# Attention-to-FFN handover: residual and second layernorm moved to GpSimd, weight split and loads reordered, PE filler streams adjusted

A Trainium2 kernel in raw Bass, reviewed for correctness before it was run.

## The reference

~~~python
import numpy as np
import jax
import jax.numpy as jnp
def _softmax(x, axis=-1):
    return jax.nn.softmax(x, axis=axis)
def _gelu(x):
    return jax.nn.gelu(x, approximate=True)
def _silu(x):
    return jax.nn.silu(x)
def _sigmoid(x):
    return jax.nn.sigmoid(x)
def _layernorm(x, axis=-1, eps=1e-05):
    m = jnp.mean(x, axis=axis, keepdims=True)
    v = jnp.var(x, axis=axis, keepdims=True)
    return (x - m) / jnp.sqrt(v + eps)
def _scatter_add(tgt, idx, src, axis=0):
    return tgt.at[idx].add(src)
def _segment_sum(src, seg, n):
    return jax.ops.segment_sum(src, seg, n)
kernel_name = 'mk_sandwich_d1_jaxref_r8_9dc564'
def setup_inputs(seed: int=0):
    np.random.seed(seed)
    _w = jnp.asarray
    def _L0_attn_setup():
        import jax, jax.numpy as jnp
        import numpy as np
        D_MODEL = 128
        NHEAD = 16
        D_K = D_MODEL // NHEAD
        MAX_REL = 128
        key = jax.random.key(seed)
        ks = jax.random.split(key, 6)
        B, S = (4, 256)
        s = 1.0 / np.sqrt(D_MODEL)
        x = jax.random.normal(ks[0], (B, S, D_MODEL), dtype=jnp.float32)
        W_qkv = jax.random.normal(ks[1], (D_MODEL, 3 * D_MODEL), dtype=jnp.float32) * s
        b_qkv = jnp.zeros((3 * D_MODEL,), dtype=jnp.float32)
        W_out = jax.random.normal(ks[2], (D_MODEL, D_MODEL), dtype=jnp.float32) * s
        b_out = jnp.zeros((D_MODEL,), dtype=jnp.float32)
        rel_bias = jax.random.normal(ks[3], (2 * MAX_REL + 1, NHEAD), dtype=jnp.float32) * 0.02
        return {'x': x, 'W_qkv': W_qkv, 'b_qkv': b_qkv, 'W_out': W_out, 'b_out': b_out, 'rel_bias': rel_bias}
    _L0_attn_in = _L0_attn_setup()
    def _L0_ffn_setup():
        import jax, jax.numpy as jnp
        import numpy as np
        D_IN, D_HID = (128, 512)
        def _ternary(key, shape):
            return jax.random.randint(key, shape, -1, 2).astype(jnp.float32)
        def _tlin(x, w, s):
            return jnp.einsum('bsi,oi->bso', x, w) * s
        key = jax.random.key(seed)
        ks = jax.random.split(key, 12)
        inv = lambda fan: 1.0 / np.sqrt(fan).astype(np.float32)
        return {'x': jax.random.normal(ks[0], (4, 256, D_IN), dtype=jnp.float32), 'w1_w': _ternary(ks[1], (D_HID, D_IN)), 'w1_s': jax.random.uniform(ks[2], (D_HID,), dtype=jnp.float32) * inv(D_IN), 'w2_w': _ternary(ks[3], (D_HID, D_IN)), 'w2_s': jax.random.uniform(ks[4], (D_HID,), dtype=jnp.float32) * inv(D_IN), 'h1_w': _ternary(ks[5], (D_HID, D_HID)), 'h1_s': jax.random.uniform(ks[6], (D_HID,), dtype=jnp.float32) * inv(D_HID), 'h2_w': _ternary(ks[7], (D_HID, D_HID)), 'h2_s': jax.random.uniform(ks[8], (D_HID,), dtype=jnp.float32) * inv(D_HID), 'w3_w': _ternary(ks[9], (D_IN, D_HID)), 'w3_s': jax.random.uniform(ks[10], (D_IN,), dtype=jnp.float32) * inv(D_HID)}
    _L0_ffn_in = _L0_ffn_setup()
    _d = {'L0_attn_x': _L0_attn_in['x'], 'L0_attn_W_qkv': _L0_attn_in['W_qkv'], 'L0_attn_b_qkv': _L0_attn_in['b_qkv'], 'L0_attn_W_out': _L0_attn_in['W_out'], 'L0_attn_b_out': _L0_attn_in['b_out'], 'L0_attn_rel_bias': _L0_attn_in['rel_bias'], 'L0_ffn_w1_w': _L0_ffn_in['w1_w'], 'L0_ffn_w1_s': _L0_ffn_in['w1_s'], 'L0_ffn_w2_w': _L0_ffn_in['w2_w'], 'L0_ffn_w2_s': _L0_ffn_in['w2_s'], 'L0_ffn_h1_w': _L0_ffn_in['h1_w'], 'L0_ffn_h1_s': _L0_ffn_in['h1_s'], 'L0_ffn_h2_w': _L0_ffn_in['h2_w'], 'L0_ffn_h2_s': _L0_ffn_in['h2_s'], 'L0_ffn_w3_w': _L0_ffn_in['w3_w'], 'L0_ffn_w3_s': _L0_ffn_in['w3_s']}
    _x0 = _d['L0_attn_x']
    _d['L0_attn_x'] = jax.random.normal(jax.random.fold_in(jax.random.key(seed), 1), (8, 256, 128), dtype=_x0.dtype)
    del _x0
    return _d
def reference(L0_attn_x, L0_attn_W_qkv, L0_attn_b_qkv, L0_attn_W_out, L0_attn_b_out, L0_attn_rel_bias, L0_ffn_w1_w, L0_ffn_w1_s, L0_ffn_w2_w, L0_ffn_w2_s, L0_ffn_h1_w, L0_ffn_h1_s, L0_ffn_h2_w, L0_ffn_h2_s, L0_ffn_w3_w, L0_ffn_w3_s):
    def _L0_attn_ref(x, W_qkv, b_qkv, W_out, b_out, rel_bias):
        import jax, jax.numpy as jnp
        import numpy as np
        D_MODEL = 128
        NHEAD = 16
        D_K = D_MODEL // NHEAD
        MAX_REL = 128
        B, S, D = x.shape
        qkv = x @ W_qkv + b_qkv
        qkv = qkv.reshape(B, S, 3, NHEAD, D_K)
        q, k, v = (qkv[:, :, 0], qkv[:, :, 1], qkv[:, :, 2])
        scores = jnp.einsum('bihd,bjhd->bhij', q, k) / jnp.sqrt(jnp.float32(D_K))
        idxs = jnp.arange(S)
        rel = jnp.clip(idxs[:, None] - idxs[None, :] + MAX_REL, 0, 2 * MAX_REL)
        bias = rel_bias[rel]
        scores = scores + jnp.transpose(bias, (2, 0, 1))[None]
        attn = jax.nn.softmax(scores, axis=-1)
        out = jnp.einsum('bhij,bjhd->bihd', attn, v).reshape(B, S, D)
        return out @ W_out + b_out
    def _L0_ffn_ref(x, w1_w, w1_s, w2_w, w2_s, h1_w, h1_s, h2_w, h2_s, w3_w, w3_s):
        import jax, jax.numpy as jnp
        import numpy as np
        D_IN, D_HID = (128, 512)
        def _ternary(key, shape):
            return jax.random.randint(key, shape, -1, 2).astype(jnp.float32)
        def _tlin(x, w, s):
            return jnp.einsum('bsi,oi->bso', x, w) * s
        h = jax.nn.silu(_tlin(x, w1_w, w1_s)) * _tlin(x, w2_w, w2_s)
        h = jax.nn.gelu(_tlin(h, h1_w, h1_s), approximate=False)
        h = jax.nn.gelu(_tlin(h, h2_w, h2_s), approximate=False)
        return _tlin(h, w3_w, w3_s)
    x = L0_attn_x
    x = x + _layernorm(_L0_attn_ref(_layernorm(x, axis=-1), L0_attn_W_qkv, L0_attn_b_qkv, L0_attn_W_out, L0_attn_b_out, L0_attn_rel_bias), axis=-1)
    x = x + _layernorm(_L0_ffn_ref(_layernorm(x, axis=-1), L0_ffn_w1_w, L0_ffn_w1_s, L0_ffn_w2_w, L0_ffn_w2_s, L0_ffn_h1_w, L0_ffn_h1_s, L0_ffn_h2_w, L0_ffn_h2_s, L0_ffn_w3_w, L0_ffn_w3_s), axis=-1)
    return x
_drawn_inputs = setup_inputs
def setup_inputs(seed=0):
    import zlib
    import numpy as np
    out = dict(_drawn_inputs(seed))
    spreads = {'L0_attn_b_qkv': (0.0, 0.1), 'L0_attn_b_out': (0.0, 0.1)}
    factors = {'L0_attn_rel_bias': 7.081}
    for name, (base, spread) in spreads.items():
        noise = np.random.default_rng([zlib.crc32(name.encode()), seed]).standard_normal(out[name].shape)
        drawn = base * np.exp(spread * noise) if base else spread * noise
        out[name] = jnp.asarray(drawn.astype(out[name].dtype))
    for name, factor in factors.items():
        out[name] = (out[name] * factor).astype(out[name].dtype)
    return out
~~~

## The kernel before

This version passed the check below.

Parts that the change does not touch are left out, as marked.

~~~python
import concourse.bass as bass
from concourse import mybir
from contextlib import ExitStack
F32 = mybir.dt.float32
F32R = mybir.dt.float32r
I32 = mybir.dt.int32
AX = mybir.AxisListType
ALU = mybir.AluOpType
ACT = mybir.ActivationFunctionType
B, S, D = 8, 256, 128
H, DK = 16, 8
HID = 512
P = 128
EPS = 1e-5
TOK = B * S
NT = TOK // P
TPB = S // P
MAX_REL = 128
REL = 2 * MAX_REL + 1
WIN = P + S
EXT = WIN + P - 1
HP = P // 2
TWIN = WIN + HP
CH = 512
NCH = TOK // CH
TPC = CH // P
BPC = CH // S
NK = HID // P
PAIRS = H // 2
GROUPS = H // 4
HALF = H // 2
PARTS = 4
KROWS = PARTS * DK
VC = DK + 1
PRING = 4
RANGES = 2
RPAIRS = PAIRS // RANGES
W1, W2, W_H1, W_H2, W3 = 0, HID, 2 * HID, 2 * HID + NK * HID, 2 * HID + 2 * NK * HID
WCOLS = W3 + NK * D
WPIECE = 512
SLOTS = 4
G_SLOT, A1_SLOT, A2_SLOT = (0, 1, 2, 1), (3, 0, 0, 3), (1, 3, 2, 1)
G_HALF, A1_HALF, A2_HALF = (0, 1, 0, 1), (1, 0, 0, 1), (1, 0, 0, 1)
UNITS = ((0, 2), (2, 2), (4, 4), (8, 4), (12, 4))
NU = len(UNITS)
UNIT_OF = (0, 1, 2, 2, 3, 3, 4, 4)
SLOT_HEAD = [s + HALF * k for s in range(PAIRS) for k in range(2)]
BY_PE = ()
BY_DVE = (2, 5)
LAST_BY_PE = (6,)
LAST_BY_DVE = (1, 2, 3, 4, 5, 7)
LOW_PAIRS = BY_PE + tuple(s for s in LAST_BY_PE if s not in BY_PE)
# ... lines 53 to 63 left out
def build(nc, x, wq, wk, wv, bqk, brows, bv, wo, bo, ext, w1, s1, w2, s2, h1, h1s, h2, h2s, w3, w3s,
          ident_in, out):
    ctx = ExitStack()
    with ctx:
        def sb(name, shape, dt=F32):
            return ctx.enter_context(nc.sbuf_tensor(name, shape, dt))
        def sem(name):
            return ctx.enter_context(nc.semaphore(name))
# ... lines 72 to 143 left out
        place = [ctx.enter_context(nc.psum_tensor(f"place{i}", [P, 2, 2 * S], F32)) for i in range(3)]
        pv = ctx.enter_context(nc.psum_tensor("pv", [P, 512], F32))
        misc = ctx.enter_context(nc.psum_tensor("misc", [P, 512], F32))
        bank = [place[0][:, 0, :], place[0][:, 1, :], place[1][:, 0, :], place[1][:, 1, :],
                place[2][:, 0, :], place[2][:, 1, :], pv[:, :], misc[:, :]]
        TBANK, QBANK, KBANK, VBANK = (7, 7, 6, 7, 7), (None, 5, 6, 7, 7), (None, 4, 7, 7, 7), (6, 6, 6, 7, 7)
        T_AT, V_AT = (0, S, 0, 0, 0), (0, S, 0, 0, 0)
# ... lines 151 to 160 left out
        SHARED = PAIRS - 2
        q_dram = nc.dram_tensor("q_parts", (2, P, TOK), F32, kind="Internal").ap()
        k_dram = nc.dram_tensor("k_parts", (3, P, TOK), F32, kind="Internal").ap()
# ... lines 164 to 257 left out
        y3_set = sem("y3_set")
        y3_norm = sem("y3_norm")
        out_set = sem("out_set")
        out_done = sem("out_done")
        block = ctx.enter_context(nc.Block())
        def parts_of(slot, k):
            return ffn_parts[:, slot, 0, k, :], ffn_parts[:, slot, 1, k, :]
        LAST = NCH - 1
        ZERO_DMAS = 2
        MROW_DMAS = 2
        PARTS_OUT = 4 * 16
        SECOND_DMAS = 8
        ROW_DMAS = 8
        POST_MOMENTS = 2 * NU
        scale = float(1.0 / DK ** 0.5)
        def matrix_of(piece):
            return sum(piece * WPIECE >= at for at in (W2, W_H1, W_H2, W3))
        WPIECES = WCOLS // WPIECE
        SPLIT_AT = ((), (0,), (1,), (2, 3), (4, 5, 6), (7, 8, 9), (10,), ())
        def wait_gate_low(eng, c, k):
            eng.wait_ge((g_lo_pool, g_lo_dve)[k % 2], c * (NK // 2) + k // 2 + 1)
        def by_dve(b):
            return BY_DVE if b + 1 < B else LAST_BY_DVE
        def by_pe(b):
            return BY_PE if b + 1 < B else LAST_BY_PE
        def by_act(b):
            return tuple(s for s in range(PAIRS) if s not in by_pe(b) + by_dve(b))
        BLANKS = (0, 0, 0, 2, 6)
        def biases_by(by, b, s):
            return sum(len(by(n)) for n in range(b)) + sum(i <= s for i in by(b))
        def wait_max_place(eng, i):
            if 2 <= i < PAIRS:
                eng.wait_ge(ms_read, i - 1)
            elif i == PAIRS:
                eng.wait_ge(ms_read, PAIRS)
            elif i > PAIRS:
                eng.wait_ge(exp_done, i - PAIRS)
        def wait_score_place(eng, i):
# ... lines 296 to 299 left out
            elif i + SHARED < B * PAIRS:
                eng.wait_ge(ms_read, i + SHARED + 1)
            else:
                eng.wait_ge(exp_done, i - 2)
        def spread_weights(copy, i, halves=range(2)):
            weights = (wq_sb, wk_sb)[i][:, :]
            for half in halves:
                src = bass.AP(tensor=weights.tensor, offset=weights.offset + half * PAIRS,
                              ap=[list(weights.ap[0]), [1, PAIRS], [0, PARTS], [H, DK]])
                to = row_w[:, i, :, 64 * half:64 * half + KROWS].rearrange("p s (a d) -> p s a d", a=PARTS)
                copy(to, src).then_inc(row_w_set[i], 1)
        def load_halves(eng, s):
            eng.dma_start(raw_halves[:, s, :],
# ... lines 313 to 325 left out
        def _(sp):
            xv = x.rearrange("(t p) d -> p t d", p=P)
            def load_x(u):
                first, tiles = UNITS[u]
                sp.dma_start(xs[:, first:first + tiles, :], xv[:, first:first + tiles, :]).then_inc(x_in[u], 16)
            load_x(0)
            sp.dma_start(ident[:, :], ident_in).then_inc(ident_loaded, 16)
# ... lines 333 to 338 left out
            for half in range(2):
                to = 64 * half + KROWS
                for rows, src in ((q_rows, zeros), (k_rows, ones)):
                    sp.dma_start(rows[to:to + 1, 1, :, :].bitcast(F32), src[0:PAIRS, :].bitcast(F32)).then_inc(extra_in, 16)
            load_halves(sp, 3)
            load_halves(sp, 4)
            load_x(3)
            for s in range(5, PAIRS):
                load_halves(sp, s)
            def store_twice(dram, first, step, src, done):
                plane, row = dram.ap[0][0], dram.ap[1][0]
                at = src.ap[0][0]
                sp.dma_start(bass.AP(tensor=dram.tensor, offset=dram.offset + first * plane,
                                     ap=[[row, P], [step * plane, 2], [1, src.shape[-1]]]),
                             bass.AP(tensor=src.tensor, offset=src.offset,
                                     ap=[[at, P], [0, 2], [1, src.shape[-1]]])).then_inc(done, 16)
            def store_parts(u):
                first, tiles = UNITS[u]
# ... lines 357 to 366 left out
            def row_dmas(b, first, pairs, done):
                for half in range(2):
                    for rows, dram, second in ((q_rows, q_dram, 0), (k_rows, k_dram, 1)):
                        for n in range(2):
                            to = 64 * half + n * 2 * DK
                            src = bass.AP(tensor=dram.tensor,
                                          offset=n * second * P * TOK + (half * HALF + first) * TOK + b * S,
                                          ap=[[H * TOK, 2 * DK], [TOK, pairs], [1, S]])
                            sp.dma_start(rows[to:to + 2 * DK, b % 2, first:first + pairs, :].bitcast(F32),
                                         src).then_inc(done, 16)
            def load_rows(b, r):
                if b % BPC == 0 and r == 0:
# ... lines 379 to 386 left out
                load_table(sp, s)
            sp.wait_ge(parts_out[1], PARTS_OUT)
            row_dmas(1, 0, PAIRS, second_rows_in)
            send_mrow(sp, 0, 0)
            for s in range(PAIRS // 2, PAIRS):
                load_table(sp, s)
            load_x(4)
            store_parts(2)
            matrices = ((W1, w1), (W2, w2), (W_H1, h1), (W_H2, h2), (W3, w3))
            for b in range(B):
                send_mrow(sp, b, 1)
                if b == 1:
                    for dst, src in ((hs[:, 0, :], s1), (hs[:, 1, :], s2), (hs[:, 2, :], h1s), (hs[:, 3, :], h2s),
                                     (w3s_sb[:, :], w3s)):
                        sp.dma_start(dst, src).then_inc(scales_in, 16)
                if b == 1:
                    sp.wait_ge(table_hi_pool, PAIRS)
                    sp.wait_ge(table_lo_set, len(LOW_PAIRS))
                if 1 <= b <= len(matrices):
                    at, src = matrices[b - 1]
                    sp.dma_start(w_lo[:, at:at + src.shape[-1]], src).then_inc(ffn_w_in[b - 1], 16)
                if b + 2 < B:
                    sp.wait_ge(st_ready, b * PAIRS + RPAIRS)
                    load_rows(b + 2, 0)
                if b == 0:
                    for dst, src in ((wo_sb[:, :], wo), (bo_bc[:, :], bo.broadcast_to((P, D)))):
                        sp.dma_start(dst, src).then_inc(out_w_in, 16)
                    store_parts(3)
                if b + 1 < B:
                    send_mrow(sp, b + 1, 0)
                if b == 3:
                    store_parts(4)
                if b + 2 < B:
                    sp.wait_ge(st_ready, b * PAIRS + PAIRS)
                    load_rows(b + 2, 1)
            ov = out.rearrange("(t p) d -> p t d", p=P)
            for c in range(NCH + 1):
                first, tiles = (c * TPC, TPC) if c < LAST else (LAST * TPC + (c - LAST) * TPB, TPB)
                sp.wait_ge(out_set, c + 1)
                sp.dma_start(ov[:, first:first + tiles, :], xs[:, first:first + tiles, :]).then_inc(out_done, 16)
            sp.wait_ge(out_done, (NCH + 1) * 16)
        @block.gpsimd
        def _(pool):
            nc.gpsimd.memset(mhalf[:, :], -0.5).then_inc(const_set, 1)
            nc.gpsimd.memset(zeros_and_ones[:, :].bitcast(F32), 1.0).then_inc(ones_set, 1)
            pool.wait_ge(ones_set, 1)
            nc.gpsimd.memset(zeros[:, :].bitcast(F32), 0.0).then_inc(ones_set, 1)
            nc.gpsimd.memset(row_w, 0.0).then_inc(row_zeros, 1)
            nc.gpsimd.memset(vx[:, :, :, DK:VC], 1.0).then_inc(const_set, 1)
            pool.wait_ge(const_set, 2)
            def inv_std(n, width, at=0):
                pool.wait_ge(var_set, n)
                nc.gpsimd.tensor_tensor(rstd[:, at:at + width], mv[:, at:at + width, 1], mhalf[:, 0:width],
                                        ALU.pow).then_inc(rstd_set, 1)
            def x_inv_std(u):
                inv_std(u + 1, UNITS[u][1], UNITS[u][0])
            def table_high(s):
                pool.wait_ge(table_in[s], 16)
                nc.gpsimd.tensor_copy(table_hi[:, s, :], raw_halves[:, s, :]).then_inc(table_hi_pool, 1)
            x_inv_std(0)
            pool.wait_ge(qk_w_in[1], 16)
            pool.wait_ge(row_zeros, 1)
            spread_weights(nc.gpsimd.tensor_copy, 1)
            x_inv_std(1)
            table_high(0)
            table_high(1)
            x_inv_std(2)
            for s in range(2, 6):
                table_high(s)
            x_inv_std(3)
            pool.wait_ge(xn_set, 4)
            table_high(6)
            table_high(7)
            def table_low(s):
                i = LOW_PAIRS.index(s)
                pool.wait_ge(table_hi_pool, s + 1)
                nc.gpsimd.tensor_tensor(table_lo[:, i, :], raw_halves[:, s, :], table_hi[:, s, :].bitcast(F32),
                                        ALU.subtract).then_inc(table_lo_set, 1)
            for s in LOW_PAIRS:
                table_low(s)
            x_inv_std(4)
            def split_weights(piece):
                pool.wait_ge(ffn_w_in[matrix_of(piece)], 16)
                if piece * WPIECE < 4 * CH:
                    pool.wait_ge(parts_out[3], PARTS_OUT)
                elif piece * WPIECE < 8 * CH:
                    pool.wait_ge(parts_out[4], PARTS_OUT)
                if piece == 0:
                    pool.wait_ge(xnT_ready, NU)
                    nc.gpsimd.memset(w_low_all_0, 1.0).then_inc(w_low_all_0_set, 1)
                if piece + 1 == WPIECES:
                    pool.wait_ge(w_low_all_0_set, piece + 1)
                cols = slice(piece * WPIECE, (piece + 1) * WPIECE)
                nc.gpsimd.tensor_copy(w_hi[:, cols], w_lo[:, cols]).then_inc(w_hi_set, 1)
                pool.wait_ge(w_hi_set, piece + 1)
                nc.gpsimd.tensor_tensor(w_lo[:, cols], w_lo[:, cols], w_hi[:, cols].bitcast(F32),
                                        ALU.subtract).then_inc(w_lo_set, 1)
                pool.wait_ge(w_lo_set, piece + 1)
                pool.wait_ge(w_low_all_0_set, piece + 1)
                last = piece + 1 == WPIECES
                if last:
                    pool.wait_ge(v_ready, NU)
                is_0 = xT[:, :] if last else w_hi[:, WCOLS - WPIECE:WCOLS]
                nc.gpsimd.tensor_scalar(is_0, w_lo[:, cols], 0.0, None, ALU.is_equal).then_inc(w_low_is_0_set, 1)
                pool.wait_ge(w_low_is_0_set, piece + 1)
                nc.gpsimd.tensor_tensor(w_low_all_0, w_low_all_0, is_0 if last else is_0.bitcast(F32),
                                        ALU.mult).then_inc(w_low_all_0_set, 1)
            for b in range(B):
                if b > 0:
                    inv_std((b - 1) * 2 + NU + 1, TPB)
                    inv_std((b - 1) * 2 + NU + 2, TPB)
                    pool.wait_ge(z_set, b)
                for piece in SPLIT_AT[b]:
                    split_weights(piece)
            def gate_parts(c):
                for k in range(0, NK, 2):
                    pool.wait_ge(gate_set, c * NK + k + 1)
                    hi, lo = parts_of(G_SLOT[c], k)
                    nc.gpsimd.tensor_copy(hi, act_f[:, G_HALF[c], k, :]).then_inc(g_hi_pool, 1)
                    pool.wait_ge(g_hi_pool, c * (NK // 2) + k // 2 + 1)
                    nc.gpsimd.tensor_tensor(lo, act_f[:, G_HALF[c], k, :], hi.bitcast(F32),
                                            ALU.subtract).then_inc(g_lo_pool, 1)
            gate_parts(0)
            gate_parts(1)
            gate_parts(2)
            inv_std((B - 1) * 2 + NU + 1, TPB)
            inv_std((B - 1) * 2 + NU + 2, TPB)
            gate_parts(3)
            for c in range(LAST):
                inv_std(c + NU + 2 * B + 1, TPC)
            for half in range(2):
                inv_std(LAST + half + NU + 2 * B + 1, TPB, LAST * TPC + half * TPB)
        @block.vector
        def _(dve):
            nc.vector.memset(blank[:, :].bitcast(F32), 0.0).then_inc(blank_set, 1)
            def moments(src, tiles, base, at=0):
                for t in range(tiles):
                    last = nc.vector.bn_stats(stats[:, t, :], src(t))
                last.then_inc(dve_order, 1)
                dve.wait_ge(dve_order, base + 1)
                for t in range(tiles):
                    last = nc.vector.bn_aggr(mv[:, at + t, :], stats[:, t, :])
                last.then_inc(dve_order, 1)
                dve.wait_ge(dve_order, base + 2)
                var = mv[:, at:at + tiles, 1]
                nc.vector.tensor_scalar(var, var, EPS, None, ALU.add).then_inc(var_set, 1)
            def normalize(dst, src, t, at=0):
                return nc.vector.tensor_scalar(dst, src, mv[:, at + t, 0:1], rstd[:, at + t:at + t + 1],
                                               ALU.subtract, ALU.mult)
            def x_moments(u):
                first, tiles = UNITS[u]
                dve.wait_ge(x_in[u], 16)
                moments(lambda t: xs[:, first + t, :], tiles, u * 2, first)
            def x_normalize(u):
                first, tiles = UNITS[u]
                dve.wait_ge(rstd_set, u + 1)
                if u >= 3:
                    dve.wait_ge(xnT_ready, 2 if u == 3 else 4)
                for t in range(tiles):
                    last = normalize(x_norm[u][:, t, :], xs[:, first + t, :], t, first)
                last.then_inc(xn_set, 1)
            def q_and_k_low(u, i):
                dve.wait_ge(qk_hi_set, (u - 1) * 2 + (i + 1))
                src = bank[(QBANK, KBANK)[i][u]][:, 0:UNITS[u][1] * P].rearrange("p (b n) -> p b n", n=S)
                nc.vector.scalar_tensor_tensor(
                    out=qk_lo[u][:, i, :].rearrange("p (b n) -> p b n", n=S),
                    in0=reverse_rows(src) if i == 0 else src, scalar=bq_sb[:, i:i + 1],
                    in1=qk_hi[u][:, i, :].bitcast(F32).rearrange("p (b n) -> p b n", n=S),
                    op0=ALU.add, op1=ALU.subtract).then_inc(qk_lo_set, 1)
            def keep_v(u):
                first, tiles = UNITS[u]
# ... lines 558 to 561 left out
                nc.vector.tensor_tensor(
                    vx[:, first:first + tiles, :, 0:DK],
                    bank[VBANK[u]][:, V_AT[u]:V_AT[u] + tiles * P].rearrange("p (t h d) -> p t h d", t=tiles, h=H),
                    bv_bc[:, :].rearrange("p (o h d) -> p o h d", o=1, h=H).broadcast_to((P, tiles, H, DK)),
                    ALU.add).then_inc(v_set, 1)
            x_moments(0)
            dve.wait_ge(qk_w_in[0], 16)
            nc.vector.tensor_scalar(wq_sb[:, :], wq_sb[:, :], scale, None, ALU.mult).then_inc(bq_scaled, 1)
            x_normalize(0)
            dve.wait_ge(row_zeros, 1)
# ... lines 572 to 575 left out
            nc.vector.tensor_scalar(brows_sb[:, 0, 0:PAIRS], brows_sb[:, 0, 0:PAIRS], scale, None,
                                    ALU.mult).then_inc(brows_scaled, 1)
            dve.wait_ge(brows_scaled, 1)
            nc.vector.tensor_tensor(low_bias[:, :, :], brows_sb[:, :, 0:PAIRS],
                                    brows_sb[:, :, PAIRS:PAIRS + 1].broadcast_to((P, 2, PAIRS)),
                                    ALU.mult).then_inc(low_bias_set, 1)
            dve.wait_ge(ident_loaded, 16)
            nc.vector.tensor_scalar(minus_ident[:, :], ident[:, :], -1.0, None, ALU.mult).then_inc(minus_set, 1)
            x_normalize(1)
            dve.wait_ge(qk_w_in[2], 16)
            nc.vector.tensor_scalar(bq_sb[:, 0:1], bq_sb[:, 0:1], scale, None, ALU.mult).then_inc(bq_scaled, 1)
            dve.wait_ge(blank_set, 1)
            nc.vector.tensor_copy(ident_wide[:, 0:2 * HP], blank[:, :]).then_inc(identr_set, 1)
            nc.vector.tensor_copy(ident_wide[:, 2 * HP:3 * HP], blank[:, 0:HP]).then_inc(identr_set, 1)
            dve.wait_ge(identr_set, 1)
            for half in range(2):
# ... lines 592 to 597 left out
            def maxima(b, s):
                dve.wait_ge(ms_ready, b * PAIRS + s + 1)
                nc.vector.tensor_reduce(
                    mx[:, s // RPAIRS, :, :, s % RPAIRS].rearrange("p i k -> p k i"),
                    max_tile(b * PAIRS + s)[:, :, :].rearrange("p k (i n) -> p k i n", i=TPB),
                    AX.X, ALU.max, negate=True).then_inc(ms_read, 1)
            def write_bias(i):
                wait_score_place(dve, i)
                dve.wait_ge(raw_in[i % PAIRS], 16)
                nc.vector.tensor_copy(score_tile(i)[:, :, :].rearrange("p k (j n) -> p k j n", j=2),
                                      pair_windows(raw[:, :, :], i % PAIRS)).then_inc(bias_set_dve, 1)
            base = POST_MOMENTS
            def weigh(b, it):
                dve.wait_ge(o_ready, b * TPB + it + 1)
                heads = misc[:, :].rearrange("p (h c) -> p h c", h=H)
                n = b * 6 + base + 1 + it
                nc.vector.reciprocal(rsum[:, :], heads[:, :, DK]).then_inc(dve_order, 1)
                dve.wait_ge(dve_order, n)
                nc.vector.tensor_tensor(
                    on[:, it, :].rearrange("p (h d) -> p h d", h=H), heads[:, :, 0:DK],
                    rsum[:, :].rearrange("p (h o) -> p h o", o=1).broadcast_to((P, H, DK)),
                    ALU.mult).then_inc(on_set, 1)
            def attn_moments(b):
                dve.wait_ge(y_ready, b + 1)
                if b == 0:
                    dve.wait_ge(out_w_in, 32)
                nc.vector.tensor_tensor(y[:, :, :], misc[:, 0:TPB * D].rearrange("p (t d) -> p t d", t=TPB),
                                        bo_bc[:, :].rearrange("p (o d) -> p o d", o=1).broadcast_to((P, TPB, D)),
                                        ALU.add).then_inc(y_read, 1)
                dve.wait_ge(y_read, b + 1)
                moments(lambda t: y[:, t, :], TPB, b * 6 + base + 2)
            def residual(b):
                dve.wait_ge(rstd_set, b * 2 + NU + 1)
                for t in range(TPB):
                    last = normalize(y[:, t, :], y[:, t, :], t)
                last.then_inc(y_norm, 1)
                dve.wait_ge(y_norm, b + 1)
                xb = xs[:, TPB * b:TPB * b + TPB, :]
                nc.vector.tensor_tensor(xb, xb, y[:, :, :], ALU.add).then_inc(x1_set, 1)
                dve.wait_ge(x1_set, b + 1)
                moments(lambda t: xs[:, b * TPB + t, :], TPB, b * 6 + base + 4)
            def second_norm(b):
                dve.wait_ge(rstd_set, b * 2 + NU + 2)
                if b > 1:
                    dve.wait_ge(zT_ready, b - 1)
                for t in range(TPB):
                    last = normalize(z[b][:, t, :], xs[:, b * TPB + t, :], t)
                last.then_inc(z_set, 1)
            def z_low(b):
                dve.wait_ge(z_hi_set, b + 1)
                tok = slice(b * S, (b + 1) * S)
                nc.vector.tensor_tensor(z_parts[:, 1, tok], misc[:, 0:S], z_parts[:, 0, tok].bitcast(F32),
                                        ALU.subtract).then_inc(z_lo_set, 1)
            for s in range(PAIRS):
                maxima(0, s)
                if s == 0:
                    x_normalize(2)
                    keep_v(0)
# ... lines 656 to 665 left out
            def largest_low():
                dve.wait_ge(w_low_all_0_set, WPIECES + 1)
                nc.vector.tensor_reduce(w_low_top[:, :], w_low_all_0, AX.X, ALU.min).then_inc(w_low_top_set, 1)
                dve.wait_ge(w_low_top_set, 1)
# ... lines 670 to 674 left out
            for s in range(2):
                if s in BY_DVE:
                    dve.wait_ge(raw_in[s], 16)
                    write_bias(s)
            for b in range(B - 1):
                for s in range(PAIRS):
                    maxima(b + 1, s)
                    if s + 2 in by_dve(b):
                        if b == 0:
                            dve.wait_ge(raw_in[s + 2], 16)
                        write_bias(b * PAIRS + s + 2)
                    elif (s + 2) % PAIRS < 2 and (s + 2) % PAIRS in BY_DVE and b + 2 < B:
                        write_bias(b * PAIRS + s + 2)
                    if b == 0:
                        if s in (2, 3):
                            q_and_k_low(3, s - 2)
                        if s == 4:
                            keep_v(3)
                        if s == 6:
                            x_moments(4)
                        if s == 7:
                            x_normalize(4)
                    if b > 0:
                        if s in (1, 2):
                            weigh(b - 1, s - 1)
                        if s == 4:
                            attn_moments(b - 1)
                        if s == 5:
                            residual(b - 1)
                        if s == 6:
                            if b in (2, 3):
                                q_and_k_low(4, b - 2)
                            if b == 4:
                                keep_v(4)
                            if b + 2 == B:
                                z_low(b - 2)
                            second_norm(b - 1)
                        if s == 7:
                            if b + 2 == B:
                                write_bias((b + 1) * PAIRS + 1)
                            elif b > 1:
                                z_low(b - 2)
            first = (B - 1) * PAIRS
            write_bias(first + 2)
            weigh(B - 2, 0)
            write_bias(first + 3)
            write_bias(first + 4)
            write_bias(first + 5)
            weigh(B - 2, 1)
            largest_low()
            write_bias(first + 7)
            attn_moments(B - 2)
            any_low()
            residual(B - 2)
            z_low(B - 3)
            second_norm(B - 2)
            base3 = base + 6 * B
            def layer_low(c, i, tiles=range(NK)):
                slot, half = ((A1_SLOT, A1_HALF), (A2_SLOT, A2_HALF))[i]
                for k in tiles:
                    dve.wait_ge((a1_hi_set, a2_hi_set)[i], c * NK + (k + 1))
                    hi, lo = parts_of(slot[c], k)
                    nc.vector.tensor_tensor(lo, act_f[:, half[c], k, :], hi.bitcast(F32),
                                            ALU.subtract).then_inc((a1_lo_set, a2_lo_set)[i], 1)
            dve.wait_ge(scales_in, 80)
            def gate_product(c, k):
                dve.wait_ge(silu_done, c * NK + (k + 1))
                if c == 2:
                    wait_gate_low(dve, 0, k)
                elif c == 3:
                    dve.wait_ge(a2_lo_set, k + 1)
                nc.vector.scalar_tensor_tensor(
                    out=act_f[:, G_HALF[c], k, :], in0=bank[gate_banks(c, k)[1]], scalar=hs[:, 1, k:k + 1],
                    in1=gate[:, k % 2, :], op0=ALU.mult, op1=ALU.mult).then_inc(gate_set, 1)
            def gate_low(c, k):
                dve.wait_ge(g_hi_act, c * (NK // 2) + k // 2 + 1)
                hi, lo = parts_of(G_SLOT[c], k)
                nc.vector.tensor_tensor(lo, act_f[:, G_HALF[c], k, :], hi.bitcast(F32),
                                        ALU.subtract).then_inc(g_lo_dve, 1)
            gate_product(0, 0)
            gate_product(0, 1)
# ... lines 756 to 761 left out
            gate_product(1, 1)
            gate_product(1, 2)
            gate_low(1, 1)
            weigh(B - 1, 0)
            gate_product(1, 3)
            gate_product(2, 0)
            gate_low(1, 3)
            gate_product(2, 1)
            weigh(B - 1, 1)
            gate_product(2, 2)
            gate_low(2, 1)
            gate_product(2, 3)
            gate_low(2, 3)
            layer_low(0, 0)
            layer_low(1, 0, (0,))
            attn_moments(B - 1)
            layer_low(1, 0, (1,))
            residual(B - 1)
            layer_low(1, 0, (2, 3))
            second_norm(B - 1)
            layer_low(0, 1)
            layer_low(1, 1, (0, 1))
            z_low(B - 1)
            layer_low(1, 1, (2, 3))
            gate_product(3, 0)
            gate_product(3, 1)
            gate_product(3, 2)
            gate_low(3, 1)
            gate_product(3, 3)
            gate_low(3, 3)
            def last_moments(c):
                dve.wait_ge(y3_set, c + 1)
                moments(lambda t: xn[:, t, :], TPC, c * 2 + base3)
            def last_norm(c):
                dve.wait_ge(rstd_set, c + (NU + 2 * B + 1))
                for t in range(TPC):
                    last = normalize(xn[:, t, :], xn[:, t, :], t)
                last.then_inc(y3_norm, 1)
                dve.wait_ge(y3_norm, c + 1)
                xc = xs[:, c * TPC:(c + 1) * TPC, :]
                nc.vector.tensor_tensor(xc, xc, xn[:, :, :], ALU.add).then_inc(out_set, 1)
            def end_moments(half):
                dve.wait_ge(last_back[half], 1)
                tokens = bank[BACK_BANK[half]].rearrange("p (t d) -> p t d", t=TPC)
                moments(lambda t: tokens[:, t, :], TPB, (LAST + half) * 2 + base3, LAST * TPC + half * TPB)
            def end_norm(half):
                n, at = LAST + half, half * TPB
                tokens = bank[BACK_BANK[half]].rearrange("p (t d) -> p t d", t=TPC)
                dve.wait_ge(rstd_set, n + (NU + 2 * B + 1))
                for t in range(TPB):
                    last = normalize(xn[:, at + t, :], tokens[:, t, :], t, LAST * TPC + at)
                last.then_inc(y3_norm, 1)
                dve.wait_ge(y3_norm, n + 1)
                first = LAST * TPC + at
                xc = xs[:, first:first + TPB, :]
                nc.vector.tensor_tensor(xc, xc, xn[:, at:at + TPB, :], ALU.add).then_inc(out_set, 1)
            last_moments(0)
            last_norm(0)
# ... lines 820 to 833 left out
        def _(act):
            for i, (dst, src) in enumerate(((wq_sb, wq), (wk_sb, wk), (bq_sb, bqk))):
                act.dma_start(dst[:, :], src).then_inc(qk_w_in[i], 16)
            act.dma_start(brows_sb[:, :, :].rearrange("p a s -> p (a s)"), brows).then_inc(brows_in, 16)
            act.dma_start(wv_sb[:, :], wv).then_inc(wv_in, 16)
# ... lines 839 to 898 left out
            def probabilities(b, s):
# ... lines 900 to 902 left out
                nc.scalar.activation(probs[:, s % PRING, :, :, :].rearrange("p k j n -> p (k j n)"),
                                     score_tile(b * PAIRS + s)[:, :, :].rearrange("p k n -> p (k n)"),
                                     ACT.Exp).then_inc(exp_done, 1)
            def write_bias(i):
                wait_score_place(act, i)
                act.wait_ge(raw_in[i % PAIRS], 16)
                nc.scalar.copy(score_tile(i)[:, :, :].rearrange("p k (j n) -> p k j n", j=2),
                               pair_windows(raw[:, :, :], i % PAIRS)).then_inc(bias_set, 1)
            def keep_weighted(b, g):
                act.wait_ge(pv_ready, b * GROUPS + (g + 1))
                nc.scalar.copy(oT[:, b % 2, g, :], reverse(pv[:, 0:S])).then_inc(oT_set, 1)
            def keep_onT(b):
                act.wait_ge(onT_ready, b + 1)
                nc.scalar.copy(onT[:, :], misc[:, 0:S]).then_inc(onT_set, 1)
            def keep_zT(b):
                act.wait_ge(zT_ready, b + 1)
                nc.scalar.copy(z_parts[:, 0, b * S:(b + 1) * S], misc[:, 0:S]).then_inc(z_hi_set, 1)
            write_bias(0)
# ... lines 921 to 1049 left out
        def _(pe):
            mm = nc.tensor.matmul
            def stream(o, weights, columns, count):
                for _ in range(count):
                    mm(o[:, 0:2 * P], weights[:, :], windows(columns[:, :], 0, 0, 2, P), start=True, stop=True,
# ... lines 1055 to 1193 left out
            def norm_T(b):
                pe.wait_ge(z_set, b + 1)
                for it in range(TPB):
                    last = nc.tensor.transpose(misc[:, it * P:(it + 1) * P], z[b][:, it, :], ident[:, :])
                last.then_inc(zT_ready, 1)
            pe.wait_ge(identr_set, 4)
            for s in range(PAIRS):
# ... lines 1201 to 1220 left out
            for b in range(B - 1):
                for s in range(PAIRS):
# ... lines 1223 to 1267 left out
                        if s == 2:
                            pe.wait_ge(xT_set, 4)
                            q_and_k(3, 0)
                        if s == 3:
                            pe.wait_ge(qk_lo_set, 5)
                            q_and_k(3, 1)
                        if s == 4:
                            pe.wait_ge(qk_lo_set, 6)
                            v(3)
                    if s == 5:
                        if b == 0:
                            pe.wait_ge(v_set, 4)
                        else:
                            pe.wait_ge(y_read, b)
                        maxima_T(b + 1, 0)
                    if s == 7:
                        if b == 0:
                            pe.wait_ge(mrow_set, 3)
                            stream(misc, blank, blank, 4)
                        if b in (2, 3):
                            pe.wait_ge(qk_lo_set, 5 + b)
                        if b == 4:
                            pe.wait_ge(v_set, 5)
                        if 1 < b < B - 2:
                            norm_T(b - 2)
                        if b + 2 == B:
                            pe.wait_ge(oT_set, (b + 1) * GROUPS - 1)
                            stream(pv, blank, blank, 2)
            def last_scores(s):
                scores(B - 1, s)
                if s in LAST_BY_PE:
                    score_bias(B - 1, s)
            last_scores(0)
            weighted(B - 2, GROUPS - 1)
            pe.wait_ge(z_lo_set, B - 3)
            maxima_T(B - 1, 1)
            last_scores(1)
            last_scores(2)
            pe.wait_ge(mrow_set, B * RANGES)
            back(B - 2, 0)
            last_scores(3)
            weighted(B - 1, 0)
            back(B - 2, 1)
            last_scores(4)
            last_scores(5)
            weighted(B - 1, 1)
# ... lines 1314 to 1324 left out
            def product(o, weight, x, exact, first=True, last=True):
# ... lines 1326 to 1329 left out
                if not exact:
                    mm(o, w_lo[:, weight], hi.bitcast(F32), start=False, stop=False)
                    done = mm(o, w_lo[:, weight], lo.bitcast(F32), start=False, stop=last)
                return done
# ... lines 1334 to 1409 left out
            def ffn(exact):
# ... lines 1411 to 1457 left out
                for half in range(2):
                    last_tokens_back(half)
            pe.wait_ge(w_hi_set, WPIECES)
            pe.wait_ge(w_lo_set, WPIECES)
            pe.wait_ge(w_low_any_set, 1)
            some_low = pe.value_load(w_low_any[0:1, 0:1].bitcast(I32))
# ... lines 1464 to 1468 left out
def kernel(**inputs):
# ... lines 1470 to 1509 left out
    args = [nc.dram_tensor(k, v.shape, mybir.dt.from_np(v.dtype), kind="ExternalInput").ap() for k, v in arrays.items()]
    out = nc.dram_tensor("out", (TOK, D), F32, kind="ExternalOutput").ap()
# ... lines 1512 to 1515 left out
~~~

## The change

The change takes the post-attention normalize, residual add and second normalize of the first seven batches off VectorE and runs them on GpSimd. VectorE keeps only the moments. The FFN weight loads move one batch earlier, and the hi/lo split is evened out to two pieces per batch, with pieces 8 and 9 taken before the pieces whose `w_hi` space is still occupied. In the last batch the bias writes and `weigh` calls are re-interleaved. The zero-matmul streams that fill PE gaps are lengthened and extended to batch 1.

~~~diff
--- before.py
+++ after.py
@@ -272,9 +272,10 @@
         scale = float(1.0 / DK ** 0.5)
         def matrix_of(piece):
             return sum(piece * WPIECE >= at for at in (W2, W_H1, W_H2, W3))
         WPIECES = WCOLS // WPIECE
-        SPLIT_AT = ((), (0,), (1,), (2, 3), (4, 5, 6), (7, 8, 9), (10,), ())
+        SPLIT_AT = ((), (0, 1), (2, 3), (8, 9), (4, 5), (6, 7), (10,), ())
+        SPLIT_ORDER = [piece for pieces in SPLIT_AT for piece in pieces]
         def wait_gate_low(eng, c, k):
             eng.wait_ge((g_lo_pool, g_lo_dve)[k % 2], c * (NK // 2) + k // 2 + 1)
         def by_dve(b):
             return BY_DVE if b + 1 < B else LAST_BY_DVE
@@ -401,11 +402,11 @@
                         sp.dma_start(dst, src).then_inc(scales_in, 16)
                 if b == 1:
                     sp.wait_ge(table_hi_pool, PAIRS)
                     sp.wait_ge(table_lo_set, len(LOW_PAIRS))
-                if 1 <= b <= len(matrices):
-                    at, src = matrices[b - 1]
-                    sp.dma_start(w_lo[:, at:at + src.shape[-1]], src).then_inc(ffn_w_in[b - 1], 16)
+                for n in ((), (0, 1), (2,), (3,), (4,))[b] if b < len(matrices) else ():
+                    at, src = matrices[n]
+                    sp.dma_start(w_lo[:, at:at + src.shape[-1]], src).then_inc(ffn_w_in[n], 16)
                 if b + 2 < B:
                     sp.wait_ge(st_ready, b * PAIRS + RPAIRS)
                     load_rows(b + 2, 0)
                 if b == 0:
@@ -464,41 +465,62 @@
                                         ALU.subtract).then_inc(table_lo_set, 1)
             for s in LOW_PAIRS:
                 table_low(s)
             x_inv_std(4)
-            def split_weights(piece):
+            def split_weights(n):
+                piece = SPLIT_ORDER[n]
                 pool.wait_ge(ffn_w_in[matrix_of(piece)], 16)
                 if piece * WPIECE < 4 * CH:
                     pool.wait_ge(parts_out[3], PARTS_OUT)
                 elif piece * WPIECE < 8 * CH:
                     pool.wait_ge(parts_out[4], PARTS_OUT)
-                if piece == 0:
+                if n == 0:
                     pool.wait_ge(xnT_ready, NU)
                     nc.gpsimd.memset(w_low_all_0, 1.0).then_inc(w_low_all_0_set, 1)
-                if piece + 1 == WPIECES:
-                    pool.wait_ge(w_low_all_0_set, piece + 1)
+                if n + 1 == WPIECES:
+                    pool.wait_ge(w_low_all_0_set, n + 1)
                 cols = slice(piece * WPIECE, (piece + 1) * WPIECE)
                 nc.gpsimd.tensor_copy(w_hi[:, cols], w_lo[:, cols]).then_inc(w_hi_set, 1)
-                pool.wait_ge(w_hi_set, piece + 1)
+                pool.wait_ge(w_hi_set, n + 1)
                 nc.gpsimd.tensor_tensor(w_lo[:, cols], w_lo[:, cols], w_hi[:, cols].bitcast(F32),
                                         ALU.subtract).then_inc(w_lo_set, 1)
-                pool.wait_ge(w_lo_set, piece + 1)
-                pool.wait_ge(w_low_all_0_set, piece + 1)
-                last = piece + 1 == WPIECES
+                pool.wait_ge(w_lo_set, n + 1)
+                pool.wait_ge(w_low_all_0_set, n + 1)
+                last = n + 1 == WPIECES
                 if last:
                     pool.wait_ge(v_ready, NU)
                 is_0 = xT[:, :] if last else w_hi[:, WCOLS - WPIECE:WCOLS]
                 nc.gpsimd.tensor_scalar(is_0, w_lo[:, cols], 0.0, None, ALU.is_equal).then_inc(w_low_is_0_set, 1)
-                pool.wait_ge(w_low_is_0_set, piece + 1)
+                pool.wait_ge(w_low_is_0_set, n + 1)
                 nc.gpsimd.tensor_tensor(w_low_all_0, w_low_all_0, is_0 if last else is_0.bitcast(F32),
                                         ALU.mult).then_inc(w_low_all_0_set, 1)
+            def pool_normalize(dst, src, t):
+                return nc.gpsimd.tensor_scalar(dst, src, mv[:, t, 0:1], rstd[:, t:t + 1], ALU.subtract, ALU.mult)
+            def residual(b):
+                inv_std(b * 2 + NU + 1, TPB)
+                pool.wait_ge(rstd_set, b * 2 + NU + 1)
+                for t in range(TPB):
+                    last = pool_normalize(y[:, t, :], y[:, t, :], t)
+                last.then_inc(y_norm, 1)
+                pool.wait_ge(y_norm, b + 1)
+                xb = xs[:, TPB * b:TPB * b + TPB, :]
+                nc.gpsimd.tensor_tensor(xb, xb, y[:, :, :], ALU.add).then_inc(x1_set, 1)
+            def second_norm(b):
+                inv_std(b * 2 + NU + 2, TPB)
+                pool.wait_ge(rstd_set, b * 2 + NU + 2)
+                if b > 1:
+                    pool.wait_ge(zT_ready, b - 1)
+                for t in range(TPB):
+                    last = pool_normalize(z[b][:, t, :], xs[:, b * TPB + t, :], t)
+                last.then_inc(z_set, 1)
+            split = 0
             for b in range(B):
                 if b > 0:
-                    inv_std((b - 1) * 2 + NU + 1, TPB)
-                    inv_std((b - 1) * 2 + NU + 2, TPB)
-                    pool.wait_ge(z_set, b)
-                for piece in SPLIT_AT[b]:
-                    split_weights(piece)
+                    residual(b - 1)
+                    second_norm(b - 1)
+                for _ in SPLIT_AT[b]:
+                    split_weights(split)
+                    split += 1
             def gate_parts(c):
                 for k in range(0, NK, 2):
                     pool.wait_ge(gate_set, c * NK + k + 1)
                     hi, lo = parts_of(G_SLOT[c], k)
@@ -624,8 +646,10 @@
                 nc.vector.tensor_tensor(y[:, :, :], misc[:, 0:TPB * D].rearrange("p (t d) -> p t d", t=TPB),
                                         bo_bc[:, :].rearrange("p (o d) -> p o d", o=1).broadcast_to((P, TPB, D)),
                                         ALU.add).then_inc(y_read, 1)
                 dve.wait_ge(y_read, b + 1)
+                if b > 0:
+                    dve.wait_ge(z_set, b)
                 moments(lambda t: y[:, t, :], TPB, b * 6 + base + 2)
             def residual(b):
                 dve.wait_ge(rstd_set, b * 2 + NU + 1)
                 for t in range(TPB):
@@ -633,8 +657,9 @@
                 last.then_inc(y_norm, 1)
                 dve.wait_ge(y_norm, b + 1)
                 xb = xs[:, TPB * b:TPB * b + TPB, :]
                 nc.vector.tensor_tensor(xb, xb, y[:, :, :], ALU.add).then_inc(x1_set, 1)
+            def x1_moments(b):
                 dve.wait_ge(x1_set, b + 1)
                 moments(lambda t: xs[:, b * TPB + t, :], TPB, b * 6 + base + 4)
             def second_norm(b):
                 dve.wait_ge(rstd_set, b * 2 + NU + 2)
@@ -698,37 +723,34 @@
                         if s in (1, 2):
                             weigh(b - 1, s - 1)
                         if s == 4:
                             attn_moments(b - 1)
-                        if s == 5:
-                            residual(b - 1)
                         if s == 6:
                             if b in (2, 3):
                                 q_and_k_low(4, b - 2)
                             if b == 4:
                                 keep_v(4)
                             if b + 2 == B:
                                 z_low(b - 2)
-                            second_norm(b - 1)
+                            x1_moments(b - 1)
                         if s == 7:
                             if b + 2 == B:
                                 write_bias((b + 1) * PAIRS + 1)
                             elif b > 1:
                                 z_low(b - 2)
             first = (B - 1) * PAIRS
             write_bias(first + 2)
+            write_bias(first + 3)
             weigh(B - 2, 0)
-            write_bias(first + 3)
             write_bias(first + 4)
+            weigh(B - 2, 1)
             write_bias(first + 5)
-            weigh(B - 2, 1)
             largest_low()
             write_bias(first + 7)
             attn_moments(B - 2)
             any_low()
-            residual(B - 2)
             z_low(B - 3)
-            second_norm(B - 2)
+            x1_moments(B - 2)
             base3 = base + 6 * B
             def layer_low(c, i, tiles=range(NK)):
                 slot, half = ((A1_SLOT, A1_HALF), (A2_SLOT, A2_HALF))[i]
                 for k in tiles:
@@ -776,8 +798,9 @@
             layer_low(1, 0, (0,))
             attn_moments(B - 1)
             layer_low(1, 0, (1,))
             residual(B - 1)
+            x1_moments(B - 1)
             layer_low(1, 0, (2, 3))
             second_norm(B - 1)
             layer_low(0, 1)
             layer_low(1, 1, (0, 1))
@@ -1282,8 +1305,9 @@
                         maxima_T(b + 1, 0)
                     if s == 7:
                         if b == 0:
                             pe.wait_ge(mrow_set, 3)
+                        if b < 2:
                             stream(misc, blank, blank, 4)
                         if b in (2, 3):
                             pe.wait_ge(qk_lo_set, 5 + b)
                         if b == 4:
@@ -1291,9 +1315,9 @@
                         if 1 < b < B - 2:
                             norm_T(b - 2)
                         if b + 2 == B:
                             pe.wait_ge(oT_set, (b + 1) * GROUPS - 1)
-                            stream(pv, blank, blank, 2)
+                            stream(pv, blank, blank, 6)
             def last_scores(s):
                 scores(B - 1, s)
                 if s in LAST_BY_PE:
                     score_bias(B - 1, s)
~~~

## The check

The check is the build for the chip, then a run in the instruction-level simulator with its race detector on. The run must end, and the outputs must be finite and agree with the reference within bounds. The ways it can end:

A. it passes
B. a data race: two accesses to the same memory (SBUF, PSUM or DRAM) that nothing orders, a PSUM bank conflict among them
C. a semaphore race: a wait that different increments can meet, or an increment or clear that is not ordered with a wait and can change what the wait sees
D. deadlock or hang: instructions wait on each other for ever, whether the build finds the cycle, the simulator stops, or the run times out
E. NaN or inf turns up in an output or on the way
F. wrong values: finite, but they differ from the reference by more than the check allows
G. a read of memory that was never written or still holds another tile's data, or an access out of bounds
H. the build refuses the kernel: no space, an operand or instruction that the hardware rules do not allow, or a check of the builder such as low-precision accumulation
I. the chip stops the program with an error

## The review, before the run

**PSUM `misc` at batch 1 (least trusted).** `if b < 2: stream(misc, blank, blank, 4)` now also writes `misc[:, 0:256]` at b=1, s=7. The only wait ahead of it in that block, `pe.wait_ge(mrow_set, 3)`, stays under `b == 0`.
- At b=1, `maxima_T(2, 0)` filled `misc` at s=5, and its evacuation corresponds to mrow_set 5.
- Unit 4's transpose also uses this bank (`TBANK[4]` is 7). It probably runs late in trip 1, since its Q and K follow in trips 2 and 3. Its evacuation would be xT_set 5.
- Neither wait is visible. The old `norm_T(3)` at b=5, s=7 also writes `misc` with no visible mrow wait, so the omitted PE code must order that evacuation, probably for every b>0.
- The xT copy is not closed by any shown line. If nothing orders it, the result is a PE write against an evacuation read.

**`mv` and `rstd` across engines.** Columns 0:2 are reused by both norms.
- Pool's `residual(b)` reads them and then increments `x1_set`. DVE's `x1_moments(b)` waits for b+1 before overwriting `mv`.
- Pool's `second_norm(b)` reads them and increments `z_set`. `attn_moments(b+1)` has the new `dve.wait_ge(z_set, b)` before its moments.
- Pool rewrites `rstd` only after the next `var_set`, which follows those waits. Safe.

**`y`, `xs`, `z`.**
- DVE rewrites `y` for b+1 only after `x1_moments(b)` has seen Pool's add finish.
- Pool waits on y_norm before the add. Its later read of `xs` follows DVE's moments, which waited on x1_set.
- `z` keeps its two-deep reuse guard, `zT_ready` ≥ b-1. The last increment covers both tile writes through in-order completion, as it did on DVE.

**Shared semaphores.** y_norm, x1_set and z_set each take 7 Pool increments and then 1 from DVE. DVE's `attn_moments(7)` waits for z_set 7, so its own increments follow all of Pool's. No ambiguous wait found.

**Counts.**
- var_set and rstd_set run 5, then two per batch in the same order.
- dve_order is still six per batch: weigh twice, attn moments 2, x1 moments 2. The moved `x1_moments` does not cross another batch's `weigh`.
- `SPLIT_ORDER` has 11 entries, each of 0..10 once, with 10 last.
- The `n + 1` thresholds match w_hi_set, w_lo_set and w_low_is_0_set. w_low_all_0_set ends at 12, which `largest_low` wants.
- Piece 10 is still split after its `w_hi` columns stop serving as scratch.

**Loads and aliasing.**
- Matrices load in trips 1, 1, 2, 3, 4 and are first split in trips 1, 1, 2, 3, 6, each behind its own `ffn_w_in`.
- Pieces 4–7 still wait for parts_out[4], and pieces 0–3 for parts_out[3].
- Pieces 8 and 9 (columns 4096–5119) have no parts wait and are now written before parts_out[4]. The bound `8 * CH` = 4096 says unit 4 ends there. This is plausible, but the allocation is not shown.
- `w_lo` loads still come after the table waits in SP order.

**Deadlock.**
- Pool's trip-4 split needs `store_parts(4)`, which needs DVE's trip-3 low parts. Those now precede the wait on Pool.
- `write_bias(first + 3)` before `weigh(6, 0)` needs exp_done 57. That needs only `last_scores(0)`, which precedes `back(6, 0)` on PE.
- `weigh(6, 1)` needs `last_scores(3)`, whose bias is already written. `largest_low` needs Pool's trip-6 split, which does not wait on it. No cycle found.

**Operands and numerics.** Pool operands appear to be SBUF only, so the Trainium skill's PSUM page, which bars GpSimd from PSUM, is respected. The two pointer scalars are both fp32. The arithmetic is the same subtract and multiply.

**Longer `pv` stream.** It still sits behind its oT_set wait, so only the count changed.

The Pool handover closes cleanly. The open point is the batch-1 stream. The author guards the other two streams explicitly, which suggests batch 1 was judged already ordered.

A 0.52, B 0.34, C 0.03, D 0.04, E 0.01, F 0.02, G 0.01, H 0.02, I 0.01

Forecast: A.

## The result

The version failed with a data race.

~~~text
PsumBankConflict: PSUM bank conflict (core 0): PE WRITE(misc) and the earlier Activation READ(misc) both use PSUM bank 7, partitions 0-31, and nothing orders them: the earlier instruction is Activation instruction #90 and engine PE is only synchronized with Activation instructions through #89. Two engines may not access one 2048-byte PSUM bank within the same 32-partition quadrant at the same time, reads included and whether or not their bytes overlap (here partitions 0-127 on Activation and 0-127 on PE): the bank is one single-ported RAM per partition and the hardware does not arbitrate. On trn2 the NEFF runs to completion and NRT reports TRAINIUM_NC_ERROR_TYPE_PSUM_COLLISION (NRT_EXEC_COMPLETED_WITH_ERR, code 1004), a colliding read can return corrupted data and a colliding Activation or DVE write is mostly dropped; measured for every pairing of a PE write, an Activation read or write and a DVE read or write in one block, clean across quadrants and across banks. Order the two with a semaphore wait, or put them on different banks. (neuron-cc's scheduler fences such pairs, in a pass concourse does not run; Tile serializes the accesses to each PSUM bank.)
Prior Instruction I-1578 : ACT TensorCopy wait:S[v_ready]>=4 out=[dt.float32@xT_set:[[512, 128], [1, 512]]] in=[dt.float32@misc_set:[[512, 128], [1, 512]]]  update:S[xT_set]++1
Current Instruction I-2761 :  PE Matmult out=[dt.float32@misc_set:[[512, 128], [1, 256]]] in=[dt.float32r@blank_set:[[128, 128], [0, 2], [1, 128]], dt.float32r@blank_set:[[128, 128], [1, 128]]] start_tensor_calc=True stop_tensor_calc=True tile_size=(128, 128) tile_position=(0, 0) 
~~~

## The repair

A later version passed the same check. Against the failing version:

~~~diff
--- before.py
+++ after.py
@@ -1300,29 +1300,28 @@
                     if s == 5:
                         if b == 0:
                             pe.wait_ge(v_set, 4)
                         else:
                             pe.wait_ge(y_read, b)
                         maxima_T(b + 1, 0)
                     if s == 7:
                         if b == 0:
                             pe.wait_ge(mrow_set, 3)
-                        if b < 2:
                             stream(misc, blank, blank, 4)
                         if b in (2, 3):
                             pe.wait_ge(qk_lo_set, 5 + b)
                         if b == 4:
                             pe.wait_ge(v_set, 5)
                         if 1 < b < B - 2:
                             norm_T(b - 2)
-                        if b + 2 == B:
+                        if b in (1, B - 2):
                             pe.wait_ge(oT_set, (b + 1) * GROUPS - 1)
-                            stream(pv, blank, blank, 6)
+                            stream(pv, blank, blank, 4)
             def last_scores(s):
                 scores(B - 1, s)
                 if s in LAST_BY_PE:
                     score_bias(B - 1, s)
             last_scores(0)
             weighted(B - 2, GROUPS - 1)
             pe.wait_ge(z_lo_set, B - 3)
             maxima_T(B - 1, 1)
             last_scores(1)
~~~

## Which parts matter

Each of these was run through the same check:

- only the part of the repair at lines 1309 to 1309 (from `if b < 2:`) of the failing version: passed the check
- only the part of the repair at lines 1317 to 1319 (from `if b + 2 == B:`) of the failing version: failed with a data race, as before

## Why

**The faulting lines.** The change split one guard into two:

- `if b == 0:` keeps `pe.wait_ge(mrow_set, 3)`.
- `if b < 2:` now holds `stream(misc, blank, blank, 4)`.

At b=1, s=7, PE therefore writes `misc[:, 0:256]` with no wait in that block. The other waits there belong to b in (2, 3), b == 4 and b + 2 == B.

**What the two instructions are.** The prior one is `ACT TensorCopy wait:S[v_ready]>=4`. It reads 512 columns of `misc`, writes `xT` and raises `xT_set`. A count of 4 on `v_ready` fits V of units 0 to 3 being finished, so this is the copy of unit 4's transposes into `xT`. `TBANK[4]` is 7, and bank 7 is `misc`. Unit 4 has four tiles, which makes 512 columns.

The current instruction is a PE matmul with both operands from `blank` and 256 output columns in `misc`. That is the shape `stream` issues.

**The trip.** Removing only `if b < 2:` puts the stream back under `if b == 0:`. The trip-0 stream is unchanged and the trip-1 stream disappears, and that run passed. The conflicting matmul is therefore from the b=1 stream.

**Why the two meet.** The code shown brackets unit 4's transposes.

- DVE issues `x_normalize(4)` in its trip 0 at s == 7, after the maxima of that step, so the transposes come later than that.
- DVE forms unit 4's low parts with `q_and_k_low(4, b - 2)` at s == 6 of trips 2 and 3, so the copy into `xT` comes before those.

That leaves trip 1 and the part of trip 2 before s == 6. The tool names the copy as the earlier access, so in the run the transposes came before the trip-1 stream. The fifth increment of `xT_set` marks the end of the copy, but the only PE wait on `xT_set` in the lines shown is `pe.wait_ge(xT_set, 4)` at b == 0, for unit 3. The tool states the gap as one instruction: the read is Activation #90, and PE is synchronized "through #89".

Before the change, no PE write to `misc` is visible at s == 7 of trip 1. `norm_T` starts at b=2, behind `pe.wait_ge(qk_lo_set, 5 + b)`, a wait for 7. That low part is built from unit 4's Q, so it follows the copy. Trip 1 had no wait because it had no visible write there to guard.

**The repair.** Deleting `if b < 2:` is the cure, and the run of that part alone passed. It removes the unordered write to bank 7, so the hazard itself is gone and the message is not merely hidden.

The edit at `if b + 2 == B:` changes nothing about the fault. Run alone, it failed as before. It adds a trip-1 stream into `pv`, bank 6, behind `oT_set` ≥ 2·4−1 = 7, and shortens the existing b = B − 2 stream from 6 matmuls to 4. It replaces the lost filler work in a bank that has a wait.

The Pool norms, the reordered split and the earlier weight loads stand in the version that passed with only the one line removed. They did not cause this failure.

**Not settled.** The PE lines that issue unit 4's transposes are left out, so their exact step in trip 1 is inferred. Keeping the stream on `misc` behind `pe.wait_ge(xT_set, 5)` should also order the pair (not run). It could stall PE.

## On a chip

Yes, if the two overlap: the Trainium skill's PSUM page reports an error and mostly wrong read data when a PE write and a ScalarE read run on one bank and quadrant together. Even without overlap, a stream that ran first would, by the code, leave zeros from `blank` in columns 0:256, and `xT` would then hold zeros for tiles 12 and 13. Nothing shown tells how close the two come in time on a chip.

## The review in hindsight

The review named the exact place and the exact pair: bank 7, unit 4's transposes, and the missing fifth `xT_set`. It wrote that the xT copy "is not closed by any shown line", then forecast A with B at 0.34.

The step that went wrong is the last one: "The author guards the other two streams explicitly, which suggests batch 1 was judged already ordered." That takes presumed intent as evidence of order. The comparison with `norm_T(3)` at b=5 covered only the maxima evacuation. It could not cover the xT copy, which by then is long past.

The shown code leaned further towards the race. The waits at s == 7 follow unit 4's stages: `qk_lo_set` 7 and 8 at b=2 and 3, then `v_set` 5 at b=4. Each protects a write to `misc` from the evacuation in flight in that trip. Trip 1 is the transposes' turn, and its counterpart, a wait for `xT_set` 5, is absent. DVE's `x_normalize(4)` at the end of its trip 0 fixes the earliest time for those transposes, so "probably runs late in trip 1" could have been firmer about the trip, though not about the step.

The wait for `xT_set` 5 could have stood in lines left out, so certainty was not available. The rest of the review, on the Pool handover and the counts, agrees with the run that passed.

## What to carry to other kernels

When filler work is extended to another loop trip, list every read and write of its PSUM bank by other engines around that trip, and any data there still to be read, and find the wait that covers each; a wait that serves one trip need not cover the next. In a software pipeline the bank's tenant can change from trip to trip, so a trip without a guard may simply have had no write to guard. Filler matmuls whose results nobody uses are still PSUM writes and need the same ordering by bank and quadrant. An open race in a changed line is not closed by the care shown in neighbouring lines.
